# A change to a kernel

A Trainium2 kernel in raw Bass. Each change is traced through the code before it is run; then its result is given, and at the end why.

## The inputs

From the reference program:

~~~python
kernel_name = 'mk_seq_preln_d1_jaxref_r4_8b9ab8'
~~~

The reference program's inputs, by name, type and shape:

~~~text
L0_attn_x: float32 [2, 1024, 512]
L0_attn_Wq: float32 [512, 64]
L0_attn_Wk: float32 [512, 64]
L0_attn_Wv: float32 [512, 128]
L0_attn_Wo: float32 [128, 512]
L0_attn_Wb: float32 [512, 64]
L0_attn_bb: float32 [64]
L0_attn_Wd: float32 [512, 64]
L0_attn_bd: float32 [64]
L0_ffn_w1: float32 [1408, 512]
L0_ffn_w2: float32 [1408, 512]
L0_ffn_w3: float32 [512, 1408]
~~~

## The kernel

This version passes the check below. Parts that the changes do not touch are left out, as marked.

~~~python
import concourse.bass as bass
from concourse import mybir
from contextlib import ExitStack
class Steps:
    def __init__(self):
        self.n = 0
    def next(self):
        self.n += 1
        return self.n
def build_gated_delta_ternary_ffn(nc, x, Wq, Wk, Wv, Wo, Wb, bb, Wd, bd, w1, w2, w3, out):
    f32, f16, u32 = mybir.dt.float32, mybir.dt.float16, mybir.dt.uint32
    ALU, ACT, AX = mybir.AluOpType, mybir.ActivationFunctionType, mybir.AxisListType
    B, T, D = x.shape
    K, V, H = Wq.shape[1], Wv.shape[1], w1.shape[0]
    P = 128
    C = T // P
    DT, HT = D // P, H // P
    G = C // 2
    NL = 7
# ... lines 20 to 23 left out
    WN = HT * D
# ... lines 25 to 27 left out
    FAST = (2, 3)
    HP = 2 * P
# ... lines 30 to 32 left out
    assert B == 2 and 2 * K == P and V == P and DT == 4 and XS * D ** 0.5 < 65504 and XS_FAST * (8 * D) ** 0.5 < 65504 and HS * D < 65504
# ... lines 34 to 38 left out
    with ctx:
# ... lines 40 to 45 left out
        x_sb = sb("x_sb", [P, B, C, D])
# ... lines 47 to 49 left out
        w12T, w3T = sb("w12T", [P, 2 * DT, H], f16), sb("w3T", [P, HT, D], f16)
        w_proj = sb("w_proj", [P, 3, DT, P])
        wqk, wbd, wv = (w_proj[:, n, :, :] for n in range(3))
        wo = sb("wo", [P, D])
        bias = sb("bias", [P, 2])
        store = sb("store", [P, C, 6 * P])
        X = sb("X", [P, NL, 2 * P])
        tot = sb("tot", [P, 2, P])
        tmk = sb("tmk", [P, 2, 2 * 2 * P])
        x_all = sb("x_all", [P, 3, B, D])
        xn = x_all[:, 0:2, :, :]
        x_wide = x_all[:, 1:3, :, :].rearrange("p a b d -> p (a b d)")
        xsum = x_wide[:, 0:4 * HP].rearrange("p (n d) -> p n d", n=4)
        xn2_flat = x_wide[:, 4 * HP:8 * HP]
        xs = sb("xs", [P, B, 2, D], f16)
        xnT = sb("xnT", [P, 2, DT, B, P])
        stats, stats2 = sb("stats", [P, C, B, 6]), sb("stats2", [P, C, B, 6])
        mv, mv2 = sb("mv", [P, C, B, 2]), sb("mv2", [P, C, B, 2])
# ... lines 68 to 74 left out
        mask = sb("mask", [P, NL, P // 2])
# ... lines 76 to 80 left out
        q12 = sb("q12", [P, QS, 2, D], f16)
        spare = xn[:, 0, :, :].rearrange("p b d -> p (b d)").bitcast(f16).rearrange("p (s d) -> p s d", d=D)
# ... lines 83 to 86 left out
        S = sb("S", [P, V])
        oT = sb("oT", [P, B, P])
# ... lines 89 to 104 left out
        flat_N = [w_proj16[:, n * 6 * HP:(n + 1) * 6 * HP] for n in range(2)]
# ... lines 106 to 108 left out
        split_S = [f.rearrange("p (n s d) -> p n s d", n=4, s=2) for f in flat_S]
# ... lines 110 to 113 left out
        u2_kept = nat[2][:, 3 * H:3 * H + 2 * HP].rearrange("p (s n) -> p s n", s=2)
        u3_kept = nat[2][:, 3 * H + 2 * HP:3 * H + 3 * HP]
# ... lines 116 to 131 left out
        resid_ready = sem("resid_ready")
# ... lines 133 to 154 left out
        stats2_ready, rstd2_ready, xn2_ready = sem("stats2_ready"), sem("rstd2_ready"), sem("xn2_ready")
        xhi_ready, xlo0_ready, xlo1_ready, xT_in = (sem("xhi_ready"), sem("xlo0_ready"), sem("xlo1_ready"),
# ... lines 157 to 160 left out
        sums_ready, T_ready = sem("sums_ready"), sem("T_ready")
# ... lines 162 to 192 left out
        for l in range(NL):
# ... lines 194 to 197 left out
            n = P // 2 ** (l + 1)
            at = 2 * (2 * P - P // 2 ** l * 2)
            return tmk[:, c % 2, at:at + 4 * n]
        def scratch(c):
            return (scratch_front if c < GATED else scratch_late)[c % 2]
        def turned(c):
            return xnT[:, c % 2, :, :, :]
        def t_bank(c, b):
            return bank[b]
        def z_bank(c):
            return bank[2]
        def wo_bank(c, b):
            return bank[b] if c == 0 else pab[b]
        def sums_at(which):
            return (lev, pd)[which][:, ABS[which]]
        UNITS = HT + DT
        LAST = (G - 1, DT - 1)
        PE_AFTER = {"levels": (2, 7), "o": (4, 9), "wo": (5, 10)}
        DVE_AFTER = {"chain0": (0, 5), "chain1": (0, 5), "masks": (2, 7), "state": (4, 9),
                     "resid": (5, 11), "norm2": (5, 11), "apply": (6, 12), "xlo": (7, 12)}
# ... lines 218 to 242 stand in the diff
        R12_AT = {0: (7,), 1: (8,)}
        R12_POOL, R3_POOL = (9, 10), (4, 5, 6, 7)
        R3_AT = {2: (0, 1), 3: (2, 3)}
        EXPS_AT = {(0, 11): (4, 5), (0, 13): (6,), (1, 12): (7,)}
        T_AT = {2: (3,), 3: (2,), 4: (4,), HT: (1,)}
        GATES_AT = {(0, 11): (4,), (0, 12): (5,), (0, 14): (6,), (1, 13): (7,)}
        R3_CUT = (0, 5 * P, H)
        def tile(c, b):
            return x_sb[:, b, c, :]
        def xT(g):
            at = WN + g * XT
            return w_nat[:, at:at + XT].bitcast(f16).rearrange("p (s t n) -> p s t n", s=2, t=DT)
        def xT_tile(c, b):
            at = 2 * (c % 2) + b
            return xT(c // 2)[:, :, :, at * P:(at + 1) * P].rearrange("p s t n -> p (s t) n")
        def xn2(b):
            return xn2_flat[:, (1 - b) * D:(2 - b) * D]
        def xT_S(g):
            at = WN + XS_AT[g][0]
            return w_nat[:, at:at + 4 * 2 * HP].bitcast(f16).rearrange("p (n s t m) -> p n s t m", n=4, s=2, t=2)
# ... lines 263 to 268 stand in the diff
            return XS_FAST if is_fast(c) else XS
        def fast_n(g, u):
            return FAST.index(g) * HT + u
        def bank_a(u):
            return (bank[2], pd)[u % 2]
        def bank_c(u):
            return bank[u % 2]
        def down_bank(g, n):
            if g in FAST:
                return (pd, bank[1], bank[0], pd, bank[2])[n]
            return bank[(2 * HT + n) % 3]
        def hid_at(g, part, j, m):
            at = (m % 2 * 2 + m // 2 if g in FAST else m) * P
            return hid[:, part, j, at:at + P]
        def tiles(ap):
            return ap.rearrange("p (t n) -> p t n", t=DT)
        carried = Steps()
        def carry_wait():
            n = carried.next()
            nc.vector.memset(idle[:, n - 1:n], 0.0)
        block = ctx.enter_context(nc.Block())
        @block.sync
        def _(sp_):
# ... lines 292 to 318 left out
            sp_.dma_start(wo[:, :], Wo).then_inc(wo_in, 16)
# ... lines 320 to 323 left out
            def turn_x(c):
                if is_fast(c):
# ... lines 326 to 329 left out
                    sp_.wait_ge(xlo0_ready, c + 1)
# ... lines 331 to 333 left out
                for b in range(B):
                    sp_.wait_ge((xlo0_ready, xlo1_ready)[b], c + 1)
# ... lines 336 to 348 left out
            def store_y(g, m):
                if (g, m) == LAST:
                    for h in range(2):
                        cols = slice(h * D // 2, (h + 1) * D // 2)
# ... lines 353 to 364 left out
            for g in range(G):
                for u in range(UNITS):
                    if g == 0:
                        for j in W12_AT.get(u, ()):
                            turn_w12(j)
                        for j in W3_AT.get(u, ()):
                            turn_w3(j)
                    for s, c in SP_AT.get((g, u), ()):
# ... lines 373 to 377 left out
        def _(pool):
            st = Steps()
            def link(ins):
                ins.then_inc(pool_steps, 1)
                pool.wait_ge(pool_steps, st.next())
            nc.gpsimd.memset(rconst[:, 0, :], LN_EPS)
            nc.gpsimd.memset(rconst[:, 1, :], -0.5)
            link(nc.gpsimd.memset(ident[:, :], 0.0))
# ... lines 386 to 388 left out
            def make_masks(levels):
                pool.wait_ge(filled, 1)
                for l in levels:
                    h, n = 2 ** l, P // 2 ** (l + 1)
                    m = level(mask[:, l, :], l)
                    link(nc.gpsimd.affine_select(out=m, in_=level(ones[:, 0:P // 2], l),
# ... lines 395 to 399 left out
            def rstd(c, n, mv, rs, scale, after=None):
                var = mv[:, c, :, 1]
                link(nc.gpsimd.tensor_tensor(ve[:, n, :], var, rconst[:, 0, :], ALU.add))
                link(nc.gpsimd.tensor_tensor(rs0[:, n, :], ve[:, n, :], rconst[:, 1, :], ALU.pow))
                link(nc.gpsimd.tensor_tensor(rs1[:, n, 0, :], rs0[:, n, :], rs0[:, n, :], ALU.mult))
                link(nc.gpsimd.tensor_tensor(rs1[:, n, 1, :], rs1[:, n, 0, :], ve[:, n, :], ALU.mult))
                link(nc.gpsimd.tensor_scalar(rs1[:, n, 0, :], rs1[:, n, 1, :], -0.5 * scale, 1.5 * scale,
                                             ALU.mult, ALU.add))
                return nc.gpsimd.tensor_tensor(rs[:, c, :], rs1[:, n, 0, :], rs0[:, n, :], ALU.mult)
            def norm(c):
                pool.wait_ge(stats_ready, steady(c) + 1)
                link(rstd(c, c, mv, rs, 1.0))
                nc.gpsimd.tensor_scalar(shift[:, c:c + 1], mv[:, c, 0, 0:1], rs[:, c, 0:1], -1.0,
                                        ALU.mult, ALU.mult).then_inc(rstd_ready, 1)
            def gates(c):
# ... lines 415 to 417 left out
                nc.gpsimd.tensor_scalar(s.z_pos, kept(c, 2, 3), bias[:, 1:2], 0.0, ALU.add, ALU.max)
                pool.wait_ge(z_ready, c + 1)
                pool.wait_ge(u_ready, c + 1)
                link(nc.gpsimd.tensor_tensor(s.sp[:, 0, :], s.u_1, s.e_d, ALU.subtract))
                link(nc.gpsimd.tensor_tensor(s.sp[:, 1, :], s.z_pos, s.z_ln, ALU.add))
                link(nc.gpsimd.tensor_tensor(s.sp[:, 1, :], s.sp[:, 1, :], s.sp[:, 0, :], ALU.subtract))
                link(nc.gpsimd.tensor_tensor(kept(c, 2, 3), s.sp[:, 1, :], kept(c, 1, 2), ALU.mult))
# ... lines 425 to 427 left out
            def fetch(c):
# ... lines 429 to 431 left out
                for l in range(NL):
# ... lines 433 to 435 left out
                    if l < NL - 1:
                        prod.then_inc(pool_steps, 1)
                    nc.gpsimd.tensor_copy(m[:, 0, :, 1], t[:, :, 0])
                    turn = nc.gpsimd.tensor_copy(m[:, 1, :, 0], t[:, :, 1])
                    if l < NL - 1:
                        pool.wait_ge(pool_steps, st.next())
                turn.then_inc(factors_ready, 1)
                nc.gpsimd.tensor_tensor(own[:, c % 2, :], kept(c, 0, 1), Gk(c, 0), ALU.mult).then_inc(own_ready, 1)
            def round12(j):
                for n in range(2):
                    at = nat[n][:, j * D:(j + 1) * D]
                    done = nc.gpsimd.tensor_scalar(at, at, inv[:, n:n + 1], ROUND, ALU.mult, ALU.add)
                done.then_inc(pool_rounded12, 1)
            def round3(k):
                t, h = k % DT, k // DT
                at = nat[2][:, t * H + R3_CUT[h]:t * H + R3_CUT[h + 1]]
                nc.gpsimd.tensor_scalar(at, at, inv[:, 2:3], ROUND, ALU.mult, ALU.add).then_inc(pool_rounded3, 1)
            def norm2(c):
                pool.wait_ge(stats2_ready, c + 1)
                rstd(c, C + c, mv2, rs2, scale_of(c)).then_inc(rstd2_ready, 1)
            def attn(s, c):
                if s == "fetch":
# ... lines 458 to 465 stand in the diff
                if c > 1:
                    pool.wait_ge(xT_in, 16 * B * (c - 1))
                if is_fast(c):
                    pool.wait_ge(xhi_ready, B * c + 2)
                    for n in range(4):
                        done = nc.gpsimd.tensor_tensor(split_S[c % 2][:, n, 1, :], xsum[:, n, :],
                                                       split_S[c % 2][:, n, 0, :], ALU.subtract)
                    done.then_inc(xlo0_ready, 1)
                    return
# ... lines 475 to 491 stand in the diff
                pool.wait_ge(lo_ready, g * HT + u - 1)
                pool.wait_ge(sig_b_ready, n + 1)
                pool.wait_ge(up_b_ready, n + 1)
                nc.gpsimd.tensor_tensor(hid32[:, u % 2, HP:2 * HP], sig[:, u % 2, HP:2 * HP], up[:, u % 2, HP:2 * HP],
                                        ALU.mult).then_inc(pool_hid, 1)
            def hidden_a(g, u):
                n = fast_n(g, u)
                pool.wait_ge(sig_a_ready, n + 1)
                pool.wait_ge(up_a_ready, n + 1)
                nc.gpsimd.tensor_tensor(hid32[:, u % 2, 0:HP], sig[:, u % 2, 0:HP], up[:, u % 2, 0:HP],
                                        ALU.mult).then_inc(pool_hid, 1)
            make_masks(range(3, NL))
            make_masks(range(0, 3))
            norm(2)
            gates(0)
            fetch(0)
            gates(1)
            norm(4)
            fetch(1)
            norm(5)
            norm(6)
            norm2(0)
            norm(7)
            xlo(0)
            xlo(1)
            gates(2)
            fetch(2)
            gates(3)
            for u in range(UNITS):
                for s, c in POOL_AT.get((0, u), ()):
                    if (s, c) != ("fetch", 2):
                        attn(s, c)
                if u == 3:
                    pool.wait_ge(steps_done, 2)
                    for j in R12_POOL:
                        round12(j)
                    for k in R3_POOL:
                        round3(k)
            gates(4)
            fetch(4)
            gates(5)
            gates(6)
# ... lines 534 to 540 stand in the diff
            for g in FAST:
                for k in range(HT + 2):
                    if k > 1:
                        hidden_a(g, k - 2)
                    for s, c in POOL_AT.get((g, k), ()):
                        attn(s, c)
                    if 1 <= k <= HT:
                        hidden_b(g, k - 1)
        @block.scalar
        def _(act):
            st = Steps()
            def link(ins):
                ins.then_inc(act_steps, 1)
                act.wait_ge(act_steps, st.next())
            for b in range(B):
                nc.scalar.dma_start(bias[half(b), 0:1], bb.rearrange("(k o) -> k o", o=1)).then_inc(bias_in, 16)
                nc.scalar.dma_start(bias[half(b), 1:2], bd.rearrange("(k o) -> k o", o=1)).then_inc(bias_in, 16)
            nc.scalar.preload_act_table_set("natural_log_exp_and_others")
            def evacuate_T(c):
                act.wait_ge(tile_T, 2 * c + 1)
                if c > 1:
# ... lines 562 to 569 left out
            def guess(c):
                for b in range(B):
                    root = rs0[:, c, b:b + 1]
                    act.wait_ge(var_ready, B * QUICK.index(c) + b + 1)
                    link(nc.scalar.activation(root, mv[:, c, b, 1:2], ACT.Ln, bias=rconst[:, 0, 0:1]))
                    nc.scalar.activation(root, root, ACT.Exp, scale=-0.5).then_inc(guess_ready, 1)
            def guess2(c):
                root = rs0[:, C + c, :]
                act.wait_ge(stats2_ready, c + 1)
                link(nc.scalar.activation(root, mv2[:, c, :, 1], ACT.Ln, bias=rconst[:, 0, 0:1]))
# ... lines 580 to 583 left out
            def apply(c):
# ... lines 585 to 596 left out
            def exps(c):
# ... lines 598 to 602 left out
                link(nc.scalar.activation(s.e_b, kept(c, 3, 4), ACT.Exp, scale=-1.0, bias=bias[:, 0:1]))
                link(nc.scalar.activation(s.e_d, s.z_abs, ACT.Exp, scale=-1.0))
# ... lines 605 to 613 left out
            def sign12(j):
# ... lines 615 to 620 left out
                for n in range(2):
                    done = nc.scalar.activation(q12[:, j % QS, n, :], nat[n][:, j * D:(j + 1) * D], ACT.Sign,
# ... lines 623 to 631 left out
                if j >= QS:
                    act.wait_ge(w3_in[j % QS], 16 * (j // QS))
                nc.scalar.activation(tiles(q3[:, j % QS, :]),
                                     nat[2].rearrange("p (t r) -> p t r", t=DT)[:, :, j * P:(j + 1) * P], ACT.Sign,
                                     bias=unround[:, 0:1]).then_inc(quantised3, 1)
            def attn(s, c):
                if s == "gt" and c < C - 1:
                    act.wait_ge(levels_done, c + 1)
                    nc.scalar.activation(GT[:, :].rearrange("p (b n) -> p b n", b=B), gt_at, ACT.Copy).then_inc(gt_ready, 1)
                if s == "oT":
                    act.wait_ge(o_done, c + 1)
                    if c > 0:
                        act.wait_ge(attn_done, c)
                    nc.scalar.activation(oT[:, :, :], oc[:, :].rearrange("p (b n) -> p b n", b=B)[:, :, 0:P],
                                         ACT.Copy).then_inc(oT_ready, 1)
                if s == "xhiN":
                    act.wait_ge(xT_in, 16 * B * (c - 1))
                    act.wait_ge(xn2_ready, B * c + 2)
                    nc.scalar.activation(split_N[c % 2][:, :, 0, :],
                                         xn2_flat[:, HP:4 * HP].rearrange("p (n d) -> p n d", n=3), ACT.Copy
                                         ).then_inc(xhi_ready, 1)
# ... lines 653 to 662 stand in the diff
                        act.wait_ge(tile_T, 2 * 7)
                    if c == 3:
                        for n in range(QS):
                            act.wait_ge(w3_in[n], 16 * len(range(n, HT, QS)))
                    for b in range(B):
                        act.wait_ge(xn2_ready, B * c + b + 1)
                        nc.scalar.activation(halves(c)[:, b, 0, :], xn2(b), ACT.Copy).then_inc(xhi_ready, 1)
            act.wait_ge(filled, 1)
            act.wait_ge(consts, 1)
            guess(0)
            evacuate_T(0)
            guess(1)
            zcopy(0)
            evacuate_T(1)
            act.wait_ge(bias_in, 64)
            link(nc.scalar.activation(bias[:, 0:1], bias[:, 0:1], ACT.Copy, scale=-1.0))
            exps(0)
            apply(2)
            vcopy(0)
            guess(3)
            zcopy(1)
# ... lines 684 to 691 left out
            attn("gt", 0)
            apply(4)
            absum(4)
            zcopy(3)
            attn("oT", 0)
# ... lines 697 to 699 left out
            attn("gt", 1)
# ... lines 701 to 703 left out
            apply(5)
            zcopy(4)
            attn("oT", 1)
# ... lines 707 to 710 left out
            apply(6)
            zcopy(5)
            evacuate_T(6)
            attn("xhi", 0)
            vcopy(5)
            guess2(1)
            apply(7)
            sign12(0)
            zcopy(6)
            attn("xhi", 1)
# ... lines 721 to 727 left out
            def group(g):
                for u in range(UNITS):
# ... lines 730 to 741 left out
                    for s, c in ACT_AT.get((g, u), ()):
                        attn(s, c)
                    if g == 0:
                        for j in W12_AT.get(u, ()):
                            sign12(j)
                        for j in W3_AT.get(u, ()):
# ... lines 748 to 750 left out
                    for c in EXPS_AT.get((g, u), ()):
                        exps(c)
            def seed(g, u):
# ... lines 754 to 759 left out
                nc.scalar.activation(bank_c(u)[:, 0:HP], bank_a(u)[:, 0:HP], ACT.Copy).then_inc(seeded, 1)
            def keep_u2(g, u):
# ... lines 762 to 765 left out
                nc.scalar.activation(u2_kept[:, u % 2, :], bank_a(u)[:, 0:HP], ACT.Copy, scale=HS / XS_FAST
                                     ).then_inc(u2_ready, 1)
            def keep_u3(g, u):
# ... lines 769 to 772 left out
                nc.scalar.activation(u3_kept[:, :], bank_a(u)[:, 0:HP], ACT.Copy, scale=HS / XS_FAST
                                     ).then_inc(u3_ready, 1)
            def sigmoid_a(g, u):
# ... lines 776 to 779 left out
                nc.scalar.activation(sig[:, u % 2, 0:HP], bank_c(u)[:, 0:HP], ACT.Sigmoid,
                                     scale=1.0 / XS_FAST).then_inc(sig_a_ready, 1)
            def sigmoid_b(g, u):
# ... lines 783 to 786 left out
                nc.scalar.activation(sig[:, u % 2, HP:2 * HP], bank_a(u)[:, 0:HP], ACT.Sigmoid,
# ... lines 788 to 793 left out
            def fast_group(g):
                for k in range(HT + 1):
# ... lines 796 to 801 left out
                    for s, c in ACT_AT.get((g, k), ()):
# ... lines 803 to 810 left out
                for u in range(HT + 1, UNITS):
                    for s, c in ACT_AT.get((g, u), ()):
                        attn(s, c)
            for g in range(G):
                if g in FAST:
# ... lines 816 to 819 left out
        def _(dve):
            st = Steps()
            def link(ins):
                ins.then_inc(dve_steps, 1)
                dve.wait_ge(dve_steps, st.next())
            def statistics(c, stats, mv, out_sem):
                carry_wait()
                for b in range(B):
                    done = nc.vector.bn_stats(stats[:, c, b, :], tile(c, b))
                link(done)
                carry_wait()
                for b in range(B):
                    done = nc.vector.bn_aggr(mv[:, c, b, :], stats[:, c, b, :])
                done.then_inc(out_sem, 1)
            def quick_norm2(c):
                dve.wait_ge(guess2_ready, 1)
                link(nc.vector.scalar_tensor_tensor(rs1[:, C + c, 0, :], mv2[:, c, :, 1], LN_EPS, rs0[:, C + c, :],
                                                    ALU.add, ALU.mult))
                link(nc.vector.scalar_tensor_tensor(rs1[:, C + c, 1, :], rs1[:, C + c, 0, :], -0.5 * XS,
                                                    rs0[:, C + c, :], ALU.mult, ALU.mult))
                nc.vector.scalar_tensor_tensor(rs2[:, c, :], rs1[:, C + c, 1, :], 1.5 * XS, rs0[:, C + c, :],
                                               ALU.add, ALU.mult).then_inc(rstd2_ready, 1)
            def quick_stats(c):
                for b in range(B):
                    dve.wait_ge(xb_in[c][b], 16)
                    carry_wait()
                    link(nc.vector.bn_stats(stats[:, c, b, :], tile(c, b)))
                    carry_wait()
                    nc.vector.bn_aggr(mv[:, c, b, :], stats[:, c, b, :]).then_inc(var_ready, 1)
            def quick_apply(c):
                for b in range(B):
                    guess, scaled, root = rs0[:, c, b:b + 1], rs1[:, c, 0, b:b + 1], rs1[:, c, 1, b:b + 1]
                    dve.wait_ge(guess_ready, B * QUICK.index(c) + b + 1)
                    link(nc.vector.scalar_tensor_tensor(scaled, mv[:, c, b, 1:2], LN_EPS, guess, ALU.add, ALU.mult))
                    link(nc.vector.scalar_tensor_tensor(root, scaled, -0.5, guess, ALU.mult, ALU.mult))
                    link(nc.vector.scalar_tensor_tensor(rs[:, c, b:b + 1], root, 1.5, guess, ALU.add, ALU.mult))
                    if c > 1:
                        dve.wait_ge(tile_T, 2 * c - 3 + b)
                    nc.vector.tensor_scalar(xn[:, c % 2, b, :], tile(c, b), mv[:, c, b, 0:1], rs[:, c, b:b + 1],
                                            ALU.subtract, ALU.mult).then_inc((xn0_ready, xn1_ready)[b], 1)
# ... lines 860 to 867 left out
            def apply(c):
# ... lines 869 to 871 left out
                nc.vector.tensor_scalar(xn[:, c % 2, 1, :], tile(c, 1), mv[:, c, 1, 0:1], rs[:, c, 1:2],
                                        ALU.subtract, ALU.mult).then_inc(xn1_ready, 1)
            def gates(c):
                s = scratch(c)
                dve.wait_ge(z_ready, c + 1)
                nc.vector.tensor_scalar(s.u_1, s.e_d, 1.0, -1.0, ALU.add, ALU.add).then_inc(u_ready, 1)
                link(nc.vector.tensor_scalar(s.e_b, s.e_b, 1.0, None, ALU.add))
                nc.vector.reciprocal(kept(c, 3, 4), s.e_b).then_inc(beta_ready, 1)
            def absum(i):
                n, q = i // QU, i % QU
                dve.wait_ge(w_in[n][q // 2], 16)
                return nc.vector.tensor_reduce(abs_part[:, n, q:q + 1], nat[n][:, q * SL:(q + 1) * SL], AX.X,
                                               ALU.add, apply_absolute_value=True)
            def sum_up(which):
                dve.wait_ge(abs_done, ABS_ACT_DONE[which])
                nc.vector.tensor_reduce(abs_sum[:, ABS[which]], abs_part[:, ABS[which], :], AX.X,
                                        ALU.add).then_inc(abs_summed, 1)
            def steps(which):
                dve.wait_ge(sums_spread, which + 1)
                link(nc.vector.tensor_scalar(gamma[:, ABS[which]], sums_at(which), 1.0 / (H * D), Q_EPS,
                                             ALU.mult, ALU.add))
                nc.vector.reciprocal(inv[:, ABS[which]], gamma[:, ABS[which]]).then_inc(steps_done, 1)
                dve.wait_ge(steps_done, which + 1)
            def round12(j):
                for n in range(2):
                    at = nat[n][:, j * D:(j + 1) * D]
                    done = nc.vector.tensor_scalar(at, at, inv[:, n:n + 1], ROUND, ALU.mult, ALU.add)
                done.then_inc(rounded12, 1)
            def round3(k):
                t, h = k % DT, k // DT
                at = nat[2][:, t * H + R3_CUT[h]:t * H + R3_CUT[h + 1]]
                nc.vector.tensor_scalar(at, at, inv[:, 2:3], ROUND, ALU.mult, ALU.add).then_inc(rounded3, 1)
            def chain(c, levels):
                for l in levels:
                    n, h = P // 2 ** (l + 1), 2 ** l
                    step = nc.vector.tensor_tensor(
                        FG(c, l + 1).rearrange("p (n h) -> p n h", h=h),
                        FG(c, l).rearrange("p (n h) -> p n h", h=h),
                        factors(c, l).unsqueeze(2).broadcast_to([P, 4 * n, h]), ALU.mult)
                    if l < NL - 1:
                        link(step)
                    else:
                        step.then_inc(chain_ready, 1)
            def attn(s, c):
                if s == "chain0":
                    dve.wait_ge(factors_ready, c + 1)
                    dve.wait_ge(stored, c + 1)
                    if c > 1:
                        dve.wait_ge(o_done, c)
                    chain(c, range(0, 4))
                if s == "chain1":
                    chain(c, range(4, NL))
                if s == "chainA":
# ... lines 925 to 949 stand in the diff
                    nc.vector.copy_predicated(
                        sc[:, :, :], ident[:, :].unsqueeze(1).broadcast_to([P, B, P]).bitcast(u32),
                        own_at.broadcast_to([P, B, P])).then_inc(scores_ready, 1)
                if s == "state" and c < C - 1:
                    dve.wait_ge(o_done, c + 1)
                    for b in range(B):
                        if c == 0:
                            done = nc.vector.tensor_copy(S[half(b), :], upd_at[half(b), :])
                        else:
                            done = nc.vector.scalar_tensor_tensor(
                                S[half(b), :], S[half(b), :], tot_of(c, NL)[half(b), :], upd_at[half(b), :],
                                ALU.mult, ALU.add)
                    done.then_inc(state_ready, 1)
                if s in ("resid", "resid0", "resid1"):
                    dve.wait_ge(attn_done, c + 1)
                    for b in {"resid": (0, 1), "resid0": (0,), "resid1": (1,)}[s]:
                        done = nc.vector.tensor_tensor(tile(c, b), tile(c, b), wo_bank(c, b)[:, :], ALU.add)
                    if s != "resid0":
                        done.then_inc(resid_ready, 1)
                if s == "norm2":
                    dve.wait_ge(resid_ready, c + 1)
                    statistics(c, stats2, mv2, stats2_ready)
                if s == "apply":
                    dve.wait_ge(rstd2_ready, c + 1)
                    if c > 0:
                        dve.wait_ge(xhi_ready, B * c)
                        dve.wait_ge(xlo0_ready, c)
                        dve.wait_ge(xlo1_ready, c)
                    for b in range(B):
                        nc.vector.tensor_scalar(xn2(b), tile(c, b), mv2[:, c, b, 0:1], rs2[:, c, b:b + 1],
                                                ALU.subtract, ALU.mult).then_inc(xn2_ready, 1)
                if s == "xlo" and is_fast(c):
                    dve.wait_ge(xT_in, 16 * B * (c - 1))
                    dve.wait_ge(xhi_ready, B * c + 1)
                    nc.vector.tensor_tensor(split_N[c % 2][:, :, 1, :],
                                            xn2_flat[:, HP:4 * HP].rearrange("p (n d) -> p n d", n=3),
                                            split_N[c % 2][:, :, 0, :], ALU.subtract).then_inc(xlo1_ready, 1)
                elif s == "xlo":
                    if c > 1:
                        dve.wait_ge(xT_in, 16 * B * (c - 1))
                    dve.wait_ge(xhi_ready, B * c + 2)
                    nc.vector.tensor_tensor(halves(c)[:, 1, 1, :], xn2(1), halves(c)[:, 1, 0, :],
                                            ALU.subtract).then_inc(xlo1_ready, 1)
# ... lines 993 to 1002 left out
            apply(2)
# ... lines 1004 to 1007 left out
            attn("chain0", 0)
            attn("chain1", 0)
            absum(0)
            attn("masks", 0)
            apply(4)
            attn("chain0", 1)
            attn("chain1", 1)
            attn("state", 0)
            mean_var(5)
            attn("masks", 1)
            attn("resid", 0)
            apply(5)
            attn("state", 1)
            mean_var(6)
            attn("norm2", 0)
            link(absum(1))
            apply(6)
            attn("resid", 1)
            sum_up(0)
            attn("apply", 0)
            mean_var(7)
            steps(0)
            attn("norm2", 1)
            round12(0)
            quick_norm2(1)
            apply(7)
            attn("xlo", 0)
            attn("apply", 1)
            evacuate_second(C - 1)
            attn("xlo", 1)
# ... lines 1038 to 1041 left out
            link(absum(11))
# ... lines 1043 to 1048 left out
            def weight_sum(n):
                if n == 3:
                    done = nc.vector.tensor_tensor(T3, up_w[1], up_w[0], ALU.subtract)
                if n == 2:
                    done = nc.vector.tensor_tensor(T2, T3, gate_w[0], ALU.add)
                if n == 4:
                    done = nc.vector.tensor_tensor(T4, gate_w[1], T2, ALU.subtract)
                if n == 1:
                    done = nc.vector.tensor_tensor(T1, up_w[0], gate_w[0], ALU.subtract)
                done.then_inc(T_ready, 1)
                dve.wait_ge(T_ready, {3: 1, 2: 2, 4: 3, 1: 4}[n])
            def add_out(g, m):
                y = tile(2 * g + m // 2, m % 2)
                for h in range(2 if (g, m) == LAST else 1):
                    cols = slice(h * D // 2, (h + 1) * D // 2) if (g, m) == LAST else slice(0, D)
                    dve.wait_ge(down_done, g * DT + m + 1 + h)
                    nc.vector.scalar_tensor_tensor(y[:, cols], down_bank(g, m + h)[:, cols], 1.0 / HS, y[:, cols],
                                                   ALU.mult, ALU.add).then_inc(y_ready, 1)
            def group(g):
                for u in range(UNITS):
# ... lines 1069 to 1077 left out
                    if 1 <= u <= HT:
                        dve.wait_ge(hi_ready, g * HT + u)
                        nc.vector.tensor_tensor(hid[:, 1, u - 1, :], hid32[:, (u - 1) % 2, :],
                                                hid[:, 0, u - 1, :], ALU.subtract).then_inc(lo_ready, 1)
                    if u >= HT:
                        for s, c in DVE_AT.get((g, u), ()):
                            attn(s, c)
                        add_out(g, u - HT)
                    for c in GATES_AT.get((g, u), ()):
                        gates(c)
                    if u < HT:
                        for s, c in DVE_AT.get((g, u), ()):
                            attn(s, c)
                    if g == 1:
                        for n in T_AT.get(u, ()):
                            weight_sum(n)
                    if g == 0:
                        for j in R12_AT.get(u, ()):
# ... lines 1096 to 1098 left out
                        for k in R3_AT.get(u, ()):
                            round3(k)
            def up_b(g, u):
                n = fast_n(g, u)
                dve.wait_ge(m5_done, n + 1)
                dve.wait_ge(u3_ready, n + 1)
                if n > 1:
                    dve.wait_ge(pool_hid, 2 * (n - 2) + 1)
                nc.vector.scalar_tensor_tensor(up[:, u % 2, HP:2 * HP], bank_c(u)[:, 0:HP], HS / XS_FAST,
                                               u3_kept[:, :], ALU.mult, ALU.add).then_inc(up_b_ready, 1)
            def up_a(g, u):
                n = fast_n(g, u)
                dve.wait_ge(m3_done, n + 1)
                dve.wait_ge(u2_ready, n + 1)
                if n > 1:
                    dve.wait_ge(pool_hid, 2 * (n - 1))
                nc.vector.scalar_tensor_tensor(up[:, u % 2, 0:HP], bank_c(u)[:, 0:HP], HS / XS_FAST,
                                               u2_kept[:, u % 2, :], ALU.mult, ALU.add).then_inc(up_a_ready, 1)
            def hidden_lo(g, u):
                dve.wait_ge(hi_ready, g * HT + u + 1)
                nc.vector.tensor_tensor(hid[:, 1, u, :], hid32[:, u % 2, :], hid[:, 0, u, :],
# ... lines 1120 to 1128 stand in the diff
                        attn(s, c)
                    if k > 1:
                        hidden_lo(g, k - 2)
                    if k > 0:
# ... lines 1133 to 1139 stand in the diff
                if g in FAST:
                    fast_group(g)
                else:
                    group(g)
        @block.tensor
        def _(pe):
            pe.wait_ge(consts, 1)
            def transposes(c, b):
                pe.wait_ge((xn0_ready, xn1_ready)[b], c + 1)
                if c > 0:
                    pe.wait_ge((xnT0_ready, xnT1_ready)[b], c)
                for t in range(DT):
                    done = nc.tensor.transpose(t_bank(c, b)[:, t * P:(t + 1) * P], xn[:, c % 2, b, t * P:(t + 1) * P],
                                               ident[:, :])
                done.then_inc(tile_T, 1)
            def project_z(c):
                pe.wait_ge(xnT0_ready, c + 1)
                pe.wait_ge(xnT1_ready, c + 1)
                if c > 0:
                    pe.wait_ge(z_copied, c)
                for a, w in enumerate((wqk, wbd)):
# ... lines 1161 to 1173 left out
            def spread(which):
                pe.wait_ge(abs_summed, which + 1)
                pe.wait_ge((resid_ready, v_stored)[which], (2, FRONT)[which])
                nc.tensor.matmul(sums_at(which), ones[:, :], abs_sum[:, ABS[which]], start=True, stop=True
                                 ).then_inc(sums_spread, 1)
            def attn(s, c):
                if s == "levels":
                    pe.wait_ge(chain_ready, c + 1)
                    if c > 0:
                        pe.wait_ge(state_ready, c)
                        pe.wait_ge(oT_ready, c)
                        if c > 1:
                            pe.wait_ge(resid_ready, c)
                    for l in range(NL - 1):
# ... lines 1188 to 1192 left out
                    for b in range(B):
                        nc.tensor.matmul(pab[b][half(0), (NL - 1) * K:NL * K], Gk(c, NL - 1)[half(b), half(0)],
                                         second(F(c, NL - 1)[half(b), :], NL - 1), start=True, stop=True)
# ... lines 1196 to 1200 left out
                    if c < C - 1:
                        for a in range(2):
                            for b in range(B):
                                done = nc.tensor.matmul(gt_at[half(a), b, :], Gk(c, NL)[half(b), half(a)],
                                                        ident[half(b), half(b)], start=True, stop=True)
                    done.then_inc(levels_done, 1)
                if s == "o":
                    pe.wait_ge(scores_ready, c + 1)
                    if c > 0:
                        pe.wait_ge(state_ready, c)
                        for a in range(2):
                            for b in range(B):
                                nc.tensor.matmul(pco[b][half(a), 0:P], S[half(b), half(a)], F(c, NL)[half(b), :],
# ... lines 1214 to 1224 left out
                if s == "wo":
# ... lines 1226 to 1231 left out
                    for b in range(B):
                        done = nc.tensor.matmul(wo_bank(c, b)[:, :], oT[:, b, :], wo[:, :], start=True, stop=True)
                    done.then_inc(attn_done, 1)
            def turn(c):
# ... lines 1236 to 1250 left out
            turn(1)
            project_v(0, (1,))
            project_z(1)
            turn(2)
            project_v(1)
            project_z(2)
            turn(3)
            project_v(2)
            attn("levels", 0)
            project_z(3)
            attn("o", 0)
            turn(4)
            project_v(3)
            pe.wait_ge(wo_in, 16)
            attn("wo", 0)
            attn("levels", 1)
            project_z(4)
            attn("o", 1)
            pe.wait_ge(resid_ready, 1)
            turn(5)
            attn("wo", 1)
# ... lines 1272 to 1274 left out
            turn(6)
            project_v(5)
            project_z(6)
            turn(7)
# ... lines 1279 to 1291 left out
            def group(g):
                pe.wait_ge(xT_in, 64 * g + 64)
                for u in range(UNITS):
# ... lines 1295 to 1309 left out
                    else:
                        m = u - HT
                        bank_free(g, 2 * HT + m)
                        for n in range(2 * HT):
# ... lines 1314 to 1317 left out
                            if m == DT - 1 and n == 2 * HT - 4 and g + 1 in FAST:
# ... lines 1319 to 1321 left out
                    for s, c in PE_AT.get((g, u), ()):
# ... lines 1323 to 1334 left out
            def down_last(g, m):
                for h in range(2):
                    cols = slice(h * D // 2, (h + 1) * D // 2)
# ... lines 1338 to 1341 left out
            def product(out, weights, u, tokens, first):
                for t in range(2):
                    for part in range(2):
                        done = nc.tensor.matmul(out[:, 0:HP], weights[:, t, u * P:(u + 1) * P], tokens[:, part, t, :],
# ... lines 1346 to 1374 left out
            def fast_group(g):
                if g == FAST[0]:
                    pe.wait_ge(T_ready, 4)
                for k in range(HT):
# ... lines 1379 to 1387 left out
                    for s, c in PE_AT.get((g, k), ()):
# ... lines 1389 to 1402 left out
                for s, c in PE_AT.get((g, HT), ()):
                    attn(s, c)
                for m in range(1, DT):
# ... lines 1406 to 1418 left out
                    for s, c in PE_AT.get((g, HT + m), ()):
                        attn(s, c)
            for g in range(G):
                if g in FAST:
# ... lines 1423 to 1445 left out
~~~

## The check

Each version is built for the chip and then run in the instruction-level simulator with its race detector on. The run must end, and the outputs must be finite and agree with the reference within bounds. A version can fail by a data race, a semaphore race, a deadlock, NaN or inf, wrong values, a read of memory that it has not written, or a refusal by the build. The simulator fills memory that was never written with NaN and refuses most reads of bytes that still belong to an earlier tile.

## Change 1, to the kernel above

~~~diff
--- before.py
+++ after.py
@@ -218,25 +218,35 @@
         ACT_AFTER = {"gt": (2, 7), "oT": (4, 9), "xhi": (7, 12)}
         POOL_AFTER = {"fetch": (0, 3), "norm2": (6, 11), "xlo": (7, 12)}
         SP_AFTER = {"turn": (7, 12)}
-        PE_FAST = {"levels": (-1, 4), "o": (1, 6), "wo": (2, 7)}
-        DVE_FAST = {"chain0": (-2, None), "chain1": (-1, None), "masks0": (0, 5), "masks1": (0.5, 5.5),
-                    "masks2": (0.5, 6), "state": (2, None), "chainA": (None, 2.5), "chainB": (None, 3),
-                    "chainC": (None, 3.5), "resid0": (4, 8), "resid1": (4.5, 8.5), "norm2": (6.5, 9.5),
-                    "apply": (7.5, 10.5), "xlo": (9, HT + 1)}
-        ACT_FAST = {"gt": (0, None), "oT": (2, 7), "xhiN": (8, HT), "xhiS": (9, HT + 1)}
-        POOL_FAST = {"fetch": (-1, 0), "norm2": (7, 10), "sums": (8, HT + 1), "xlo": (9, HT + 1)}
-        SP_FAST = {"turn": (10, 12)}
-        def placed(plain, fast):
+        DOWN = 2 * HT
+        DVE_NEXT_FAST = DVE_AFTER | {"xlo": (8, 13)}
+        ACT_NEXT_FAST = {"gt": (2, 7), "oT": (4, 9), "xhiN": (7, 12), "xhiS": (8, 13)}
+        SP_NEXT_FAST = {"turn": (9, 13)}
+        PE_FAST = {"levels": (-1, 5), "o": (1, 8), "wo": (2, 9)}
+        DVE_FAST = {"chain0": (-2, None), "chain1": (-1, None),
+                    "chainA": (None, 2.5), "chainB": (None, 3), "chainC": (None, 3.5), "chainD": (None, 4),
+                    "chainE": (None, 4.5), "masks0": (0, 6.5), "masks1": (0, 7), "masks2": (0, 7.5),
+                    "masks3": (0, 8), "state": (2, None), "resid0": (5, 10.5), "resid1": (6, 11),
+                    "xlo": (DOWN, DOWN + 2), "xloS": (None, DOWN + 2), "norm2a": (8.5, DOWN), "norm2b": (9, DOWN),
+                    "apply": (10, DOWN + 1), "sums": (None, DOWN + 1)}
+        ACT_FAST = {"gt": (0, None), "oT": (2, 9), "xhiN": (HT, HT + 2), "xhiS": (HT + 1, HT + 2)}
+        POOL_FAST = {"fetch": (-1, 0), "sums0": (10, None), "sums1": (11, None), "xlo": (HT + 1, None),
+                     "norm2": (9, HT + 1)}
+        SP_FAST = {"turn": (HT + 1, HT + 2)}
+        def placed(plain, next_fast, fast):
             at = {}
             for g in range(G - 1):
-                for s, units in (fast if g in FAST else plain).items():
+                for s, units in (fast if g in FAST else next_fast if g + 1 in FAST else plain).items():
                     for k, u in enumerate(units):
                         if u is not None:
                             key = (g, u) if u >= 0 else (g - 1, UNITS + u)
                             at.setdefault(key, []).append((s, 2 * g + 2 + k))
             return at
-        PE_AT, DVE_AT = placed(PE_AFTER, PE_FAST), placed(DVE_AFTER, DVE_FAST)
-        ACT_AT, POOL_AT, SP_AT = placed(ACT_AFTER, ACT_FAST), placed(POOL_AFTER, POOL_FAST), placed(SP_AFTER, SP_FAST)
+        PE_AT = placed(PE_AFTER, PE_AFTER, PE_FAST)
+        DVE_AT = placed(DVE_AFTER, DVE_NEXT_FAST, DVE_FAST)
+        ACT_AT = placed(ACT_AFTER, ACT_NEXT_FAST, ACT_FAST)
+        POOL_AT = placed(POOL_AFTER, POOL_AFTER, POOL_FAST)
+        SP_AT = placed(SP_AFTER, SP_NEXT_FAST, SP_FAST)
         W12_FRONT = 3
         W12_AT = {0: (3, 4), 1: (5, 6), 2: (7, 8), 3: (9, 10)}
         W3_AT = {4: (0, 1), 5: (2, 3), 6: (4,), 7: (5, 6), 8: (7, 8), 9: (9, 10)}
@@ -263,6 +273,10 @@
         def xT_N(g):
             at = WN + XS_AT[g][1]
             return w_nat[:, at:at + 3 * 2 * HP].bitcast(f16).rearrange("p (n s t m) -> p n s t m", n=3, s=2, t=2)
+        def A11(b):
+            return xn2(b)[:, 0:HP]
+        def A12(b):
+            return xn2(b)[:, HP:D]
         def is_fast(c):
             return c // 2 in FAST
         def scale_of(c):
@@ -458,8 +472,10 @@
                     fetch(c)
                 if s == "norm2":
                     norm2(c)
-                if s == "sums":
-                    sums(c)
+                if s == "sums0":
+                    sums0(c)
+                if s == "sums1":
+                    sums1(c)
                 if s == "xlo":
                     xlo(c)
             def xlo(c):
@@ -475,17 +491,16 @@
                 pool.wait_ge(xhi_ready, B * c + 1)
                 nc.gpsimd.tensor_tensor(halves(c)[:, 0, 1, :], xn2(0), halves(c)[:, 0, 0, :],
                                         ALU.subtract).then_inc(xlo0_ready, 1)
-            def sums(c):
+            def sums0(c):
                 pool.wait_ge(xn2_ready, B * c + 2)
                 pool.wait_ge(xhi_ready, B * c)
                 pool.wait_ge(xlo0_ready, c)
                 pool.wait_ge(tile_T, 2 * C)
-                a1, a2 = xn2(0)[:, 0:HP], xn2(0)[:, HP:D]
-                b1, b2 = xn2(1)[:, 0:HP], xn2(1)[:, HP:D]
-                nc.gpsimd.tensor_tensor(xsum[:, 2, :], a1, b1, ALU.subtract)
-                link(nc.gpsimd.tensor_tensor(xsum[:, 0, :], b1, b2, ALU.add))
-                link(nc.gpsimd.tensor_tensor(xsum[:, 1, :], xsum[:, 0, :], a1, ALU.subtract))
-                nc.gpsimd.tensor_tensor(xsum[:, 3, :], a2, xsum[:, 1, :], ALU.subtract).then_inc(sums_ready, 1)
+                nc.gpsimd.tensor_tensor(xsum[:, 2, :], A11(0), A11(1), ALU.subtract)
+                link(nc.gpsimd.tensor_tensor(xsum[:, 0, :], A11(1), A12(1), ALU.add))
+            def sums1(c):
+                link(nc.gpsimd.tensor_tensor(xsum[:, 1, :], xsum[:, 0, :], A11(0), ALU.subtract))
+                nc.gpsimd.tensor_tensor(xsum[:, 3, :], A12(0), xsum[:, 1, :], ALU.subtract).then_inc(sums_ready, 1)
             def hidden_b(g, u):
                 n = fast_n(g, u)
                 pool.wait_ge(hi_ready, g * HT + u - 1)
@@ -534,7 +549,8 @@
             fetch(5)
             for c in (4, 5):
                 norm2(c)
-                sums(c)
+                sums0(c)
+                sums1(c)
                 xlo(c)
             fetch(6)
             gates(7)
@@ -653,10 +669,7 @@
                 if s == "xhiS":
                     act.wait_ge(sums_ready, c - 2 * FAST[0] + 1)
                     nc.scalar.activation(split_S[c % 2][:, :, 0, :], xsum[:, :, :], ACT.Copy).then_inc(xhi_ready, 1)
-                if s == "xhi" and is_fast(c):
-                    attn("xhiN", c)
-                    attn("xhiS", c)
-                elif s == "xhi":
+                if s == "xhi":
                     if c > 1:
                         act.wait_ge(xT_in, 16 * B * (c - 1))
                     if c == 1:
@@ -925,25 +938,49 @@
                     dve.wait_ge(factors_ready, c + 1)
                     dve.wait_ge(stored, c + 1)
                     dve.wait_ge(o_done, c)
-                    chain(c, range(0, 2))
+                    chain(c, (0,))
                 if s == "chainB":
-                    chain(c, range(2, 4))
+                    chain(c, (1, 2))
                 if s == "chainC":
-                    chain(c, range(4, NL))
-                if s in ("masks", "masks0", "masks1", "masks2"):
+                    chain(c, (3,))
+                if s == "chainD":
+                    chain(c, (4, 5))
+                if s == "chainE":
+                    chain(c, (6,))
+                if s == "norm2a":
+                    dve.wait_ge(resid_ready, c + 1)
+                    carry_wait()
+                    nc.vector.bn_stats(stats2[:, c, 0, :], tile(c, 0))
+                if s == "norm2b":
+                    link(nc.vector.bn_stats(stats2[:, c, 1, :], tile(c, 1)))
+                    carry_wait()
+                    for b in range(B):
+                        done = nc.vector.bn_aggr(mv2[:, c, b, :], stats2[:, c, b, :])
+                    done.then_inc(stats2_ready, 1)
+                if s == "sums":
+                    dve.wait_ge(xhi_ready, B * c)
+                    nc.vector.tensor_tensor(xsum[:, 2, :], A11(0), A11(1), ALU.subtract)
+                    link(nc.vector.tensor_tensor(xsum[:, 0, :], A11(1), A12(1), ALU.add))
+                    link(nc.vector.tensor_tensor(xsum[:, 1, :], xsum[:, 0, :], A11(0), ALU.subtract))
+                    nc.vector.tensor_tensor(xsum[:, 3, :], A12(0), xsum[:, 1, :], ALU.subtract).then_inc(sums_ready, 1)
+                if s == "xloS":
+                    dve.wait_ge(xhi_ready, B * c + 2)
+                    nc.vector.tensor_tensor(split_S[c % 2][:, :, 1, :], xsum[:, :, :], split_S[c % 2][:, :, 0, :],
+                                            ALU.subtract).then_inc(xlo0_ready, 1)
+                if s in ("masks", "masks0", "masks1", "masks2", "masks3"):
                     dve.wait_ge(levels_done, c + 1)
                     if c == 0:
                         dve.wait_ge(masks_made, 2)
                     else:
                         dve.wait_ge(o_done, c)
                     scores = lev[:, :].rearrange("p (b n) -> p b n", b=B)
-                    for l in {"masks": range(NL), "masks0": range(3), "masks1": range(3, 6), "masks2": range(6, NL)}[s]:
+                    for l in {"masks": range(NL), "masks0": (0, 1), "masks1": (2, 3), "masks2": (4, 5), "masks3": (6,)}[s]:
                         n, h = P // 2 ** (l + 1), 2 ** l
                         link(nc.vector.copy_predicated(
                             sc[:, :, :].rearrange("p b (n two h) -> p b n two h", two=2, h=h)[:, :, :, 1, :],
                             level(mask[:, l, :], l).unsqueeze(1).broadcast_to([P, B, n, h]).bitcast(u32),
                             scores[:, :, l * K:(l + 1) * K].rearrange("p b (n h) -> p b n h", h=h)))
-                    if s in ("masks0", "masks1"):
+                    if s in ("masks0", "masks1", "masks2"):
                         return
                     if c < C - 1:
                         dve.wait_ge(gt_ready, c + 1)
@@ -1120,9 +1157,8 @@
                                         ALU.subtract).then_inc(lo_ready, 1)
             def fast_group(g):
                 for k in range(HT + 1):
-                    if k < HT:
-                        for s, c in DVE_AT.get((g, k), ()):
-                            attn(s, c)
+                    for s, c in DVE_AT.get((g, k), ()):
+                        attn(s, c)
                     if k > 0:
                         up_b(g, k - 1)
                     for s, c in DVE_AT.get((g, k + 0.5), ()):
@@ -1133,7 +1169,7 @@
                         up_a(g, k - 1)
                 hidden_lo(g, HT - 1)
                 for u in range(HT, UNITS):
-                    for s, c in DVE_AT.get((g, u), ()):
+                    for s, c in DVE_AT.get((g, DOWN + u - HT), ()):
                         attn(s, c)
                     add_out(g, u - HT)
             for g in range(G):
~~~

### Trace

1. The diff, in order.
- Placement tables: `placed` takes a third table, `next_fast`. New keys are chainD, chainE, masks3, norm2a, norm2b, sums (DVE), xloS, sums0 and sums1. `DOWN = 2 * HT`.
- `A11`, `A12` are views of `xn2(b)`.
- Pool: `sums` is split into `sums0`/`sums1`, and the explicit calls for tiles 4 and 5 follow.
- ACT: the fast branch of "xhi" goes.
- DVE: finer chain and mask steps, split norm2, new "sums" (writes `xsum`, increments sums_ready) and "xloS" (writes `split_S`, increments xlo0_ready).
- DVE `fast_group`: integer keys now run through k = HT, and the tail reads keys DOWN + u - HT.

2. Numbers. `C = T // P` with T = 1024 and `G = C // 2` give G = 4, C = 8, with `FAST = (2, 3)` and `is_fast(c)` as `c // 2 in FAST`. Schedules for j reach 10, so HT = 11, UNITS = 15, DOWN = 22. `placed` gives g=0 plain (tiles 2, 3), g=1 next_fast (tiles 4, 5), g=2 fast (tiles 6, 7).

3. Is any key never visited? The DVE visits 0..11, the halves to 11.5, then 22..25. The table uses up to 11, halves to 10.5, and 22, 23, 24. ACT loops over k 0..11 and then 12..14, and its keys are 0, 2, 9, 11, 12, 13. Pool loops k 0..12, and its keys 9, 10, 11, 12 are reached. SP keys 12 and 13 lie within UNITS. PE keys 5, 8, 9 are in range(HT). chain0/chain1 of tile 6 land at (1,13) and (1,14). Every step is issued.

4. Does the removed "xhi" fast branch leave a call uncovered? "xhi" appears only in `ACT_AFTER`, now used for g=0 (tiles 2, 3), and in the explicit calls for 0 and 1. Tiles 4 and 5 get xhiN at (1,7), (1,12) and xhiS at (1,8), (1,13). xhiN(4) waits xn2_ready >= 10, from apply(4) at (1,6); xhiS(4) waits sums_ready >= 1, from Pool. DVE xlo(4) waits xhi_ready >= 9. No cycle arises there.

5. Chains and masks. Levels for tile 7: (0,), (1,2), (3,), (4,5), (6,) cover 0..6 once. Level 6 increments `chain_ready`; the others are linked. The DVE emits it at 4.5 and PE levels(7) is at k=5. Masks (0,1), (2,3), (4,5), (6,) cover all levels, and masks0..2 return early. For tile 6 all four stand at key 0 in dict order. Each `copy_predicated` of the level loop is linked, so write after write on `sc` is covered.

6. norm2a/norm2b. Tile 6: 8.5 and 9; tile 7: both at 22. norm2a waits resid_ready >= c+1 and carries it with `carry_wait()`. norm2b links the second `bn_stats`, and VectorE's queue is strict FIFO, the same pattern as `statistics`, where only the last of the two is linked. Two `carry_wait()` per tile, as before, so `idle` columns do not grow.

7. Pool for tile 6. norm2(6) at k=9 waits stats2_ready >= 7 from DVE k=9, issued before up_b(8). apply(6) at DVE k=10 waits rstd2_ready >= 7. sums0(6) at Pool k=10 waits `xn2_ready, B * c + 2` = 14, which apply(6) brings. `link` on `xsum[:, 0, :]` closes the read in sums1 at k=11. xhiS(6) at ACT 12 waits sums_ready >= 3. Pool xlo(6) at 12 waits xhi_ready >= 14, then norm2(7) waits stats2_ready >= 8 from DVE key 22. DVE key 22 runs xlo(6) (xhi_ready >= 13 from ACT 11), then norm2a/b(7). No circular wait is visible.

8. Could sums_ready or xlo0_ready, now incremented by two engines, race? DVE apply(7) at key 23 waits `xlo0_ready, c` = 7, which is Pool's xlo(6). That itself waited xhi_ready >= 14, which followed sums_ready >= 3. So Pool's increments all precede DVE's to 4 and to 8. The orders are closed.

9. Is overwriting `xsum` in DVE sums(7) safe against earlier readers? Readers are xhiS(6) on ACT and sums1(6) and xlo(6) on Pool. `dve.wait_ge(xhi_ready, B * c)` = 14 and xlo0_ready >= 7 cover them.

10. Does sums(7) read finished data? At key 23 the list is apply(7), sums(7), adjacent. apply ends with
`nc.vector.tensor_scalar(xn2(b), tile(c, b), ... ).then_inc(xn2_ready, 1)` for b = 0, 1. sums opens with `dve.wait_ge(xhi_ready, B * c)` and at once issues `nc.vector.tensor_tensor(xsum[:, 2, :], A11(0), A11(1), ALU.subtract)`. `A11(1)` is `xn2(1)[:, 0:HP]`, bytes written by the immediately preceding VectorE instruction. The next reads `A12(1)` too.
The only wait between is xhi_ready >= 14, which apply(7) had already required through its own `xhi_ready, B * c`; it says nothing about xn2_ready reaching 16. The Pool form had `pool.wait_ge(xn2_ready, B * c + 2)`; the DVE form lost it.

11. Does queue order close that? The Trainium skill's VectorE page says the DRAIN does not make a same-engine read after write safe: a following op was measured reading a stale tail of the tile just written, and a semaphore is needed. The printed DVE code otherwise puts a completion wait on such pairs: `link` in `quick_norm2`, `dve.wait_ge(T_ready, ...)`, `dve.wait_ge(steps_done, which + 1)`, resid_ready before norm2a. No `link` follows apply(7), and no instruction or other wait lies between. The first sums op reading `xn2(1)` is unordered with its writer.

12. xloS(7) at key 24 waits xhi_ready >= 16, which implies sums_ready >= 4, so `xsum` is complete. xT_in >= 192 was waited for by xlo(7) just before, so `split_S[1]` is free. The operands are SBUF tensors, legal for VectorE.

13. Weighing. Schedules, counts and two-engine semaphores hold on the printed lines. The one open pair is apply(7) writing `xn2` against DVE sums(7) reading it with no wait on xn2_ready. It holds on every schedule, as both stand back to back on one queue. Values may well be right in the simulator, yet its race detector should report a data race. Nothing found would deadlock earlier.

Verdict before the run: it fails with a data race (chance of passing: 7 in 100).

### Result

The version failed with a data race.

~~~text
RaceCondition: Single-core race (core 0)
READ(x_all) without proper synchronization with prior op WRITE(x_all) which is DVE instruction #457, but this READ is only synchronized with DVE instructions through #455.
Prior Instruction I-2824 : DVE TensorScalarPtr wait:S[xlo1_ready]>=7 out=[dt.float32@x_all_set+2560:[[3072, 128], [1, 512]]] in=[dt.float32@x_sb_set+3584:[[8192, 128], [1, 512]], dt.float32@mv2_set+28:[[32, 128], [1, 1]], dt.float32@rs2_set+14:[[16, 128], [1, 1]]] op0=AluOpType.subtract reverse0=False op1=AluOpType.mult reverse1=False apply_transpose=False is_tensor_scalar_addr=False is_scalar_tensor_tensor=False is_tensor_tensor_scan=False negate_second_output=False  update:S[xn2_ready]++1
Current Instruction I-2827 : DVE TensorTensor wait:S[xhi_ready]>=14 out=[dt.float32@x_all_set+1536:[[3072, 128], [1, 256]]] in=[dt.float32@x_all_set+2560:[[3072, 128], [1, 256]], dt.float32@x_all_set+2048:[[3072, 128], [1, 256]]] op=AluOpType.subtract 
~~~

## Trying a fix

Step 10 found this fault. The READ, `wait:S[xhi_ready]>=14`, is the first subtract of `sums` for tile 7. The reported WRITE, #457 at x_all+2560, is `xn2(0)`; `xn2(1)`, at +2048, lacks the same wait. Both writes increment `xn2_ready`; its count of 16 covers the pair.

~~~diff
--- before.py
+++ after.py
@@ -959,4 +959,5 @@
                     done.then_inc(stats2_ready, 1)
                 if s == "sums":
+                    dve.wait_ge(xn2_ready, B * c + 2)
                     dve.wait_ge(xhi_ready, B * c)
                     nc.vector.tensor_tensor(xsum[:, 2, :], A11(0), A11(1), ALU.subtract)
~~~

For tile 7, `B * c + 2` is 16, reached only when both writes of `apply` are complete, so every read of `xn2` in `sums` is ordered. Both increments come from instructions already ahead on the VectorE queue, so the wait adds no cycle. `xlo` and `xloS` are covered through `xhi_ready`. The remaining risk is a fault in the later tail or in left-out lines of the last group, which looks small. Chance of passing: 93 in 100.

The patched version passed the check.

The pass bears out the missing wait and shows no second fault behind it; the patched version was not run on a chip. The patch cures the fault for both halves of `xn2`. `sums` stays on the DVE with the new placement, and the only thing given up is starting its first subtract before both writes of `apply` are complete. The printed code shows no other place to mend.

## Why change 1 failed

The deciding rule is the checker's, and the Trainium skill's VectorE page agrees with it: queue order does not order a read after a write on the same engine, and the DRAIN does not make it safe. Before the change, the Pool form's `pool.wait_ge(xn2_ready, B * c + 2)` protected these reads.

Harm on a chip is unclear. The page measured stale data in the last ≈32 bf16 columns of the previous op's tile, and one intervening DVE op removed it. Here `xn2(0)` has the b = 1 write in between, the first `sums` op reads only columns 0 to 255 of the 512 in `xn2(1)`, and the tail is read one op later.

The trace in hindsight. Step 10 decided it, by comparing the waits of the Pool form with those of the DVE form, and step 11 holds with it.

Steps 10 and 11 put the weight on `xn2(1)`, while the checker named `xn2(0)`. Both lacked the same wait and both are read by that first op, so the cause is the same.

The `x_sb` row of 8192 elements in the message, 2 × 8 × 512, confirms C = 8 in step 2. HT = 11 there was inferred from the schedules. The patched version differs from the failing one only by the added wait, so its pass also settles, for the simulator, the schedule, deadlock and two-engine semaphore doubts of steps 3 to 9 and 12.

To carry over. When a computation moves to the engine that produces its inputs, list the waits of the old form and check that each one is either kept or already implied by a wait that still comes before the access; on VectorE, queue order does not replace a completion wait between a write and the read that follows.
